# A change to a kernel

A Trainium2 kernel in raw Bass. Each change is traced through the code before it is run; then its result is given, and at the end why.

## The inputs

The reference program's inputs, by name, type and shape:

~~~text
L0_attn_x: float32 [4, 1024, 128]
L0_attn_w_down_q: float32 [64, 128]
L0_attn_w_down_kv: float32 [64, 128]
L0_attn_w_up_q: float32 [1024, 64]
L0_attn_w_up_k: float32 [1024, 64]
L0_attn_w_up_v: float32 [1024, 64]
L0_attn_w_out: float32 [128, 1024]
L0_attn_ln_scale: float32 [128]
L0_attn_ln_bias: float32 [128]
L0_ffn_router_kernel_DE: float32 [128, 8]
L0_ffn_kernel_gating_EDF: float32 [8, 128, 256]
L0_ffn_kernel_up_EDF: float32 [8, 128, 256]
L0_ffn_kernel_down_EFD: float32 [8, 256, 128]
~~~

## The kernel

This version passes the check below. Parts that the changes do not touch are left out, as marked.

~~~python
from contextlib import ExitStack
from itertools import count
import numpy as np
import concourse.bass as bass
from concourse import mybir
F32 = mybir.dt.float32
F32R = mybir.dt.float32r
F16 = mybir.dt.float16
BF16 = mybir.dt.bfloat16
U32 = mybir.dt.uint32
ALU = mybir.AluOpType
ACT = mybir.ActivationFunctionType
AX = mybir.AxisListType.X
P = 128
B, S, D = 4, 1024, 128
H, DH = 16, 64
E, F = 8, 256
# ... lines 18 to 20 left out
SCALE = 1.0 / 8.0
TILES = S // P
HALF = 512
CHUNKS = S // HALF
PAIRS = H // 2
STEPS = 16
FT = F // P
VW = 130
VLO = VW - DH
WBLOCKS = 5
GROUPS = PAIRS * B
LAST = GROUPS - 1
EXPERT_UNITS = CHUNKS * E
UNITS = B * EXPERT_UNITS
DOWN_LAG = 2
ADDS = E - 1
HALF_TILES = HALF // P
ROUTE = 17
ROUTE_PARTS = range(8)
FIRST_TURNED, SECOND_TURNED = 1, 4
PROJ = ((1, 0), (1, 1), (0, 0), (0, 1))
SCANS = 2 * TILES
SCORE_BANKS, JOB_BANKS = 3, 3
KEY_TILES = 2 * STEPS
# ... lines 45 to 52 left out
TURN_STEPS = (9, 1)
W_TURN_STEP, MIX_STEP, WEIGHTS_STEP = 10, 12, 9
# ... lines 55 to 61 stand in the diff
    return LAST_OUT_STEPS if g == LAST else OUT_STEPS
def jobs_in(g, s):
    jobs = []
    if g < LAST:
# ... lines 66 to 88 left out
FIRST_SIDES = [k for k in range(JOB_BANKS) if k != BANK_OF[("turn", LAST, 1)]]
# ... lines 90 to 92 left out
def program(nc, x, w_pairs, w_out, w_down, ln_scale, ln_bias, router, w_gate, w_up, w_dn,
            rope_cos, rope_sin, identity, expert_rows, expert_ids, out):
    with ExitStack() as ctx:
        def sb(name, shape, dt=F32, where=ctx):
            return where.enter_context(nc.sbuf_tensor(name, shape, dt))
        def sem(name):
            return ctx.enter_context(nc.semaphore(name))
        psum = ctx.enter_context(nc.psum_tensor("psum", [P, 8, HALF], F32))
        score_ps = [psum[:, i] for i in range(SCORE_BANKS)]
        bank = [psum[:, SCORE_BANKS + i] for i in range(JOB_BANKS)]
# ... lines 103 to 107 left out
        wrow_ps = psum[:, 4]
        down_ps = psum[:, 5]
        side_ps = [psum[:, 6 + i] for i in range(2)]
        first_ps = [bank[k] for k in FIRST_SIDES]
# ... lines 112 to 115 left out
        ident = sb("ident", [P, P])
# ... lines 117 to 120 left out
        x_front = raw_two[:].rearrange("p (t d) -> p t d", d=D)
        oacc = sb("oacc", [D, B, S])
        moments_x = sb("moments_x", [P, B * TILES, 2])
        rstd_x = sb("rstd_x", [P, B * TILES])
        stats = sb("stats", [P, B * TILES, 6])
# ... lines 126 to 133 stand in the diff
            cos_sb = sb1("cos_sb", [P, S])
            sin_sb = sb1("sin_sb", [P, S])
            c_both = [[sb1(f"c_both{i}{b}", [P, S], F16) for b in range(B)] for i in range(2)]
# ... lines 137 to 140 left out
            t_sin = [sb1(f"t_sin{i}", [P, HALF]) for i in range(2)]
# ... lines 142 to 201 left out
        hot_2 = sb("hot_2", [P, TILES, E])
        hot_w1 = sb("hot_w1", [P, TILES, E])
# ... lines 204 to 215 stand in the diff
        zT_hi = sb("zT_hi", [D, S], F32R)
        zT_lo = sb("zT_lo", [D, S], F32R)
        wg_hi = sb("wg_hi", [D, E * F], F32R)
        wg_lo = sb("wg_lo", [D, E * F], F32R)
        wu_hi = sb("wu_hi", [D, E * F], F32R)
# ... lines 221 to 229 stand in the diff
        wrow_sb = [sb(f"wrow_sb{i}", [P, HALF]) for i in range(2)]
        f_lo = [sb(f"f_lo{i}", [P, FT, HALF], F32R) for i in range(3)]
        weighed = [sb(f"weighed{i}", [D, HALF]) for i in range(2)]
        dT = [sb(f"dT{c}", [D, HALF]) for c in range(CHUNKS)]
        consts_in, tables_in, eps_set, fills_done = sem("consts_in"), sem("tables_in"), sem("eps_set"), sem("fills_done")
        x_in = [sem(f"x_in{b}") for b in range(B)]
        x_first, x_rest = sem("x_first"), sem("x_rest")
# ... lines 237 to 250 left out
        out_ready, attn_taken, aT_hi_done = sem("out_ready"), sem("attn_taken"), sem("aT_hi_done")
        out_copied, out_added = sem("out_copied"), sem("out_added")
# ... lines 253 to 257 left out
        scores_ready, probs_done = sem("scores_ready"), sem("probs_done")
        lo_dve, lo_pool = sem("lo_dve"), sem("lo_pool")
# ... lines 260 to 265 stand in the diff
        st_done, mv_done, dev_done, inv_done = (
            [sem(f"{name}{k}") for k in range(3)] for name in ("st_done", "mv_done", "dev_done", "inv_done"))
        z_done, nf_done = sem("z_done"), sem("nf_done")
        z_turned, z_copied, z_hi_done, z_lo_done = sem("z_turned"), sem("z_copied"), sem("z_hi_done"), sem("z_lo_done")
        logits_ready, route_dve, route_act = sem("logits_ready"), sem("route_dve"), sem("route_act")
        w_turned, wT_done = sem("w_turned"), sem("wT_done")
# ... lines 272 to 276 left out
        d_turned, d_taken, result_done, stored = sem("d_turned"), sem("d_taken"), sem("result_done"), sem("stored")
        experts = [(w_gate, wg_hi, wg_lo), (w_up, wu_hi, wu_lo), (w_dn, wn_hi, wn_lo)]
        first_consts = ((ident, identity), (scale_sb, ln_scale), (bias_sb, ln_bias), (wd_sb, w_down))
        tables = ((cos_sb, rope_cos), (sin_sb, rope_sin))
        FRONT_TILES = [slice(0, TILES), slice(TILES, B * TILES)]
# ... lines 282 to 288 stand in the diff
            return 2 * ((PAIRS - 1) * B + b + 1)
        def batch_of(t, b):
            return t[:, bass.ds(b * TILES, TILES), :]
        def in_dram(t, b):
            return t[bass.ds(b, 1)].rearrange("b (t p) d -> p (b t) d", p=P)
        @block.sync
        def _(sp):
            sp.dma_start(batch_of(x_front, 0), in_dram(x, 0)).then_inc(x_in[0], 16)
            for dst, src in first_consts:
                sp.dma_start(dst[:], src).then_inc(consts_in, 16)
            def load_blocks(pair):
                sp.dma_start(w_raw[:], w_pairs[bass.ds(pair, 1)].rearrange("a p c n -> p (a c) n")).then_inc(raw_in, 16)
            def load_output(pair):
                sp.dma_start(wo_raw[:], w_out[bass.ds(pair, 1)].rearrange("a p n -> (a p) n")).then_inc(wo_in, 16)
            load_blocks(0)
            load_output(0)
            for dst, src in tables:
                sp.dma_start(dst[:], src).then_inc(tables_in, 16)
            for b in range(1, B):
                sp.dma_start(batch_of(x_front, b), in_dram(x, b)).then_inc(x_in[b], 16)
            def put_latents(b):
                for part, (src, done) in enumerate(((c_hi, c_hi_done), (c_lo, c_lo_done))):
                    sp.wait_ge(done, b + 1)
# ... lines 312 to 366 left out
            for g in range(LAST):
# ... lines 368 to 382 left out
                if g < LAST - 1:
                    put_lone(g + 2)
                if g % B == 0 and g // B < PAIRS - 1:
                    sp.wait_ge(w_turned_ready, g // B + 1)
                    load_blocks(g // B + 1)
                    sp.wait_ge(mix_ready, g // B + 1)
                    load_output(g // B + 1)
            put_score(LAST, 1)
# ... lines 391 to 405 stand in the diff
            sp.wait_ge(stored, 16 * B)
        @block.tensor
        def _(pe):
            def free(before):
# ... lines 410 to 422 left out
                elif kind == "out":
                    pe.wait_ge(out_copied, 2 * n + (at + 1))
# ... lines 425 to 541 left out
            def turn_tokens(side, src, at, signal, banks=side_ps):
                for t in range(HALF_TILES):
                    mm = pe.transpose(banks[side][:, t * P:(t + 1) * P], src(at * HALF_TILES + t), ident[:])
                mm.then_inc(signal, 1)
            def channels(n):
                return lambda t: oacc[:, n, t * P:(t + 1) * P]
            def normed(t):
                return z_sb[:, t, :]
            def expert_sums(t):
                return dT[t // HALF_TILES][:, t % HALF_TILES * P:(t % HALF_TILES + 1) * P]
            def router_logits(n):
                pe.wait_ge(z_copied, CHUNKS * n + CHUNKS)
                for t in range(TILES):
                    mm = pe.matmul(sides(n)[0][:, t * E:(t + 1) * E], zT[:, t * P:(t + 1) * P], router_sb[:],
                                   start=True, stop=True)
# ... lines 557 to 563 stand in the diff
                for k, (w, z) in enumerate(((w_hi, zT_hi), (w_lo, zT_hi), (w_hi, zT_lo))):
                    mm = pe.matmul(dst, w[:, f0:f0 + P], z[:, c * HALF:(c + 1) * HALF], start=k == 0, stop=k == 2)
                return mm
            def gate(unit):
                b, u = divmod(unit, EXPERT_UNITS)
# ... lines 569 to 573 left out
                for ft in range(FT):
                    mm = hidden(gate_ps[:, ft, :], wg_hi, wg_lo, e, ft, c)
                mm.then_inc(gate_ready, 1)
            def up(unit):
# ... lines 578 to 580 left out
                for ft in range(FT):
                    mm = hidden(up_ps[:, ft, :], wu_hi, wu_lo, e, ft, c)
                mm.then_inc(up_ready, 1)
# ... lines 584 to 592 left out
            def down(unit):
# ... lines 594 to 599 left out
                for ft in range(FT):
                    w0 = (e * FT + ft) * D
                    for k, (w, f) in enumerate(((wn_hi, f_hi), (wn_lo, f_hi), (wn_hi, f_lo))):
                        mm = pe.matmul(down_ps, w[:, w0:w0 + D], f[unit % 3][:, ft, :],
                                       start=ft == 0 and k == 0, stop=ft == FT - 1 and k == 2)
                mm.then_inc(down_done, 1)
            def beside_unit(b, u):
                n = b + 1
                front = n < B
# ... lines 609 to 614 left out
                if u in (FIRST_TURNED, SECOND_TURNED):
# ... lines 616 to 618 left out
                    elif u >= DOWN_LAG:
                        pe.wait_ge(wrow_done, EXPERT_UNITS * b + u - DOWN_LAG + 1)
                    else:
                        pe.wait_ge(wrow_done, EXPERT_UNITS * b + u - DOWN_LAG + 1)
# ... lines 623 to 657 stand in the diff
            def first_input(s):
                if s == 1:
# ... lines 660 to 674 stand in the diff
                pe.wait_ge(n_ready[b], 1)
                if b:
                    pe.wait_ge(h_done, b)
                for t in range(TILES):
                    mm = pe.transpose(flat(turn_ps)[:, t * P:(t + 1) * P], n_front[1 - b % 2][:, t, :], ident[:])
                mm.then_inc(n_turned, 1)
            def latents(b):
# ... lines 682 to 684 left out
                for c in range(CHUNKS):
                    mm = pe.matmul(latent_ps[:, c, :], wd_sb[:], hT[:, c * HALF:(c + 1) * HALF], start=True, stop=True)
                mm.then_inc(c_ready, 1)
                if b:
                    pe.wait_ge(cv_done, b)
                for t in range(TILES):
                    mm = pe.matmul(rows_ps[:, t * DH:(t + 1) * DH], hT[:, t * P:(t + 1) * P], wd_sb[:, DH:P],
                                   start=True, stop=True)
                mm.then_inc(rows_ready, 1)
# ... lines 694 to 747 left out
        def _(act):
# ... lines 749 to 806 left out
            def copy_projected(m, c, src=None):
                act.wait_ge(out_ready, 4 * m + (c + 3))
                act.activation(o_part[c][:], bank[BANK_OF[("out", m, c)]] if src is None else src, ACT.Copy).then_inc(out_copied, 1)
            def exponent(g, s, i):
                tile = 2 * s + i
                act.wait_ge(scores_ready, g * KEY_TILES + (tile + 1))
                act.activation(probs[s % 4][:, i, :], score_ps[tile % SCORE_BANKS], ACT.Exp,
                               scale=SCALE).then_inc(probs_done, 1)
            def deviations(k, n):
                act.wait_ge(mv_done[k], n + 1)
                act.activation(ln_dev[k][:], ln_mv[k][:, :, 1], ACT.Sqrt, bias=eps[:]).then_inc(dev_done[k], 1)
            def copy_input(n, c):
                act.wait_ge(z_turned, CHUNKS * n + (c + 1))
                act.activation(zT[:, c * HALF:(c + 1) * HALF], sides(n)[c], ACT.Copy).then_inc(z_copied, 1)
            def split_input(n, c):
                cols = slice(c * HALF, (c + 1) * HALF)
                act.wait_ge(z_copied, CHUNKS * n + 2)
                act.activation(zT_hi[:, cols], zT[:, cols], ACT.Copy).then_inc(z_hi_done, 1)
            def router_exp(n):
                act.wait_ge(route_dve, ROUTE * n + 2)
                act.activation(lexp[:], lg[:], ACT.Exp).then_inc(route_act, 1)
            def chosen_exp(n):
                act.wait_ge(route_dve, ROUTE * n + 7)
# ... lines 830 to 846 stand in the diff
                    act.wait_ge(fuse_done, unit - 1)
                act.activation(act_sb[unit % 2][:], gate_ps, ACT.Silu).then_inc(act_done, 1)
            def high(unit):
# ... lines 850 to 852 left out
                act.activation(f_hi[unit % 3][:], fuse[unit % 2][:], ACT.Copy).then_inc(f_hi_done, 1)
            def copy_weights(unit):
# ... lines 855 to 857 left out
                act.activation(wrow_sb[unit % 2][:], wrow_ps, ACT.Copy).then_inc(wrow_done, 1)
            def beside_unit(b, u):
                n = b + 1
                front = n < B
                if b == 0 and u == 0:
                    for c in range(CHUNKS):
                        split_attention(LAST, c, last_ps[c])
# ... lines 865 to 895 stand in the diff
                act.activation(experts[k][1][:], stage[k], ACT.Copy).then_inc(stage_hi, 1)
            def first_input(s):
                if s in (2, 6):
                    split_expert_weights(s // 6)
                if s == OUTPUT_NORM:
# ... lines 901 to 914 stand in the diff
                    if g < LAST:
# ... lines 916 to 963 left out
            act.wait_ge(c_in, 64 * B)
# ... lines 965 to 971 stand in the diff
                    activate(unit + 1)
                if unit >= DOWN_LAG:
                    copy_weights(unit - DOWN_LAG)
# ... lines 975 to 981 stand in the diff
        @block.vector
        def _(dve):
# ... lines 984 to 987 left out
            def split_output(pair):
                dve.wait_ge(wo_hi_done, pair + 1)
                dve.tensor_tensor(wo_lo[:], bank[BANK_OF[("mix", pair, 0)]][:, 0:D], wo_hi[:], ALU.subtract).then_inc(wo_done, 1)
# ... lines 991 to 994 left out
            def normalise(src, dst, means, inverse, tiles=range(TILES)):
                for t in tiles:
                    last = dve.tensor_scalar(dst[:, t, :], src[:, t, :], means[:, t, 0:1], inverse[:, t:t + 1],
                                             ALU.subtract, ALU.mult)
                return last
            def front_moments(k):
                tiles = range(B * TILES)[FRONT_TILES[k]]
                for t in tiles:
                    if t % TILES == 0:
                        dve.wait_ge(x_in[t // TILES], 16)
                    last = dve.bn_stats(stats[:, t, :], x_front[:, t, :])
                last.then_inc(ln_stats, 1)
                dve.wait_ge(ln_stats, k + 1)
                for t in tiles:
                    last = dve.bn_aggr(moments_x[:, t, :], stats[:, t, :])
# ... lines 1010 to 1061 left out
            def low(g, s):
                dve.wait_ge(probs_done, g * KEY_TILES + (2 * s + 2))
# ... lines 1064 to 1072 left out
            def normalise_values(g, half):
# ... lines 1074 to 1078 left out
                dve.tensor_tensor(attn[:, qh * 4:(qh + 1) * 4, h * DH:(h + 1) * DH], acc[:, :, 0:DH],
                                  o_rden[half % 2][:].unsqueeze(2).to_broadcast([P, 4, DH]),
                                  ALU.mult).then_inc(o_done, 1)
            def add_residual(n, half):
                dve.wait_ge(o_turned, CHUNKS * n + (half + 1))
                x1 = batch_of(x_all, n)
                for t in half_of(half):
# ... lines 1086 to 1098 stand in the diff
                    last = dve.bn_stats(ln_st[k][:, t, :], src[:, t, :])
                if half:
                    last.then_inc(st_done[k], 1)
            def means_of(k, n):
                dve.wait_ge(st_done[k], n + 1)
                standing()
                for t in range(TILES):
                    last = dve.bn_aggr(ln_mv[k][:, t, :], ln_st[k][:, t, :])
                last.then_inc(mv_done[k], 1)
            def inverses(k, n):
                dve.wait_ge(dev_done[k], n + 1)
                if k == 2 and n:
                    dve.wait_ge(nf_done, n)
                dve.reciprocal(ln_inv[k][:], ln_dev[k][:]).then_inc(inv_done[k], 1)
            def output_shift(n):
                dve.wait_ge(inv_done[2], 3 * n + 1)
                dve.scalar_tensor_tensor(out=out_shift[:], in0=ln_mv[2][:, :, 0], scalar=-1.0, in1=ln_inv[2][:],
                                         op0=ALU.mult, op1=ALU.mult).then_inc(inv_done[2], 1)
                dve.wait_ge(inv_done[2], 3 * n + 2)
                dve.wait_ge(x_shift_done, n + 1)
# ... lines 1119 to 1138 stand in the diff
                dve.tensor_tensor(zT_lo[:, cols], zT[:, cols], zT_hi[:, cols], ALU.subtract).then_inc(z_lo_done, 1)
            def over(t):
                return t.unsqueeze(2).to_broadcast([P, TILES, E])
            def route(n, part):
                def step(ins, k):
                    ins.then_inc(route_dve, 1)
                    dve.wait_ge(route_dve, ROUTE * n + k)
                if part == 0:
                    dve.wait_ge(logits_ready, n + 1)
                    logits = sides(n)[0][:, 0:TILES * E].rearrange("p (t e) -> p t e", e=E)
                    step(dve.tensor_reduce(lmax[:], logits, AX, ALU.max), 1)
                    step(dve.tensor_tensor(lg[:], logits, over(lmax[:]), ALU.subtract), 2)
                elif part == 1:
                    dve.wait_ge(route_act, 2 * n + 1)
                    step(dve.tensor_reduce(lsum[:], lexp[:], AX, ALU.add), 3)
                    step(dve.reciprocal(lrec[:], lsum[:]), 4)
                elif part == 2:
                    step(dve.tensor_tensor(pr[:], lexp[:], over(lrec[:]), ALU.mult), 5)
                    standing()
                    for t in range(TILES):
                        last = dve.max(top[:, t, :], pr[:, t, :])
                    step(last, 6)
                elif part == 3:
                    step(dve.tensor_tensor(gap[:], top[:, :, 1], top[:, :, 0], ALU.subtract), 7)
                    standing()
                    for t in range(TILES):
                        last = dve.max_index(top_at[:, t, :], top[:, t, :], pr[:, t, :])
                    step(last, 8)
                elif part == 4:
                    step(dve.tensor_copy(top_f[:], top_at[:]), 9)
                    dve.tensor_tensor(hot_1[:], ids_sb[:], over(top_f[:, :, 0]), ALU.is_equal)
                    step(dve.tensor_tensor(hot_2[:], ids_sb[:], over(top_f[:, :, 1]), ALU.is_equal), 10)
                elif part == 5:
                    dve.wait_ge(route_act, 2 * n + 2)
                    step(dve.tensor_scalar(eden[:], egap[:], 1.0, None, ALU.add), 11)
                    step(dve.reciprocal(w_1[:], eden[:]), 12)
                elif part == 6:
                    step(dve.tensor_tensor(w_2[:], egap[:], w_1[:], ALU.mult), 13)
                    dve.tensor_tensor(hot_w1[:], hot_1[:], over(w_1[:]), ALU.mult)
                    step(dve.tensor_tensor(hot_w2[:], hot_2[:], over(w_2[:]), ALU.mult), 14)
# ... lines 1179 to 1184 stand in the diff
                dve.wait_ge(up_ready, unit + 1)
                dve.wait_ge(act_done, unit + 1)
                if unit >= 2:
                    dve.wait_ge(f_lo_done, unit - 1)
                dve.tensor_tensor(fuse[unit % 2][:], up_ps, act_sb[unit % 2][:], ALU.mult).then_inc(fuse_done, 1)
            def scale(unit):
# ... lines 1191 to 1196 left out
                    dve.wait_ge(summed, sums_added(unit - 2))
                dst = weighed[unit % 2] if e else dT[chunk % CHUNKS]
# ... lines 1199 to 1207 stand in the diff
                front = n < B
# ... lines 1209 to 1267 stand in the diff
                dve.tensor_tensor(lo[:], stage[k], hi[:], ALU.subtract).then_inc(stage_lo, 1)
            def first_input(s):
                if s == 2:
                    dve.wait_ge(x_first, 16)
                    for half in range(CHUNKS):
                        add_residual(0, half)
                if s == 3:
                    for half in range(CHUNKS):
                        statistics(0, 0, res_sb, half)
                    means_of(0, 0)
                if s == OUTPUT_NORM:
# ... lines 1279 to 1304 stand in the diff
                    if g and s == TURN_STEPS[1]:
                        take_maxima(g, 1)
                    if g < LAST:
# ... lines 1308 to 1326 left out
            normalise(x_front, n_front[1], moments_x, rstd_y, range(TILES)).then_inc(n_ready[0], 1)
# ... lines 1328 to 1361 left out
            for g in range(LAST):
                attend(g)
# ... lines 1364 to 1370 stand in the diff
                lagged(LAST, s, True)
            for unit in range(UNITS + DOWN_LAG):
                if unit < UNITS:
                    combine(unit)
                if unit >= DOWN_LAG:
# ... lines 1376 to 1384 stand in the diff
        @block.gpsimd
        def _(pool):
            def rope_add(n, j):
                a, t = PROJ[j]
                pool.wait_ge(swap_in[j % 2], 32 * (2 * n + j // 2 + 1))
                part = rot[a][:, t * HALF:(t + 1) * HALF]
                pool.tensor_tensor(part, part, t_swapped[j % 2][:], ALU.subtract).then_inc(rope_sum, 1)
# ... lines 1392 to 1395 left out
            def low(g, s):
                pool.wait_ge(probs_done, g * KEY_TILES + (2 * s + 2))
# ... lines 1398 to 1401 left out
            def add_projected(m, b, c):
                total = oacc[:, b, c * HALF:(c + 1) * HALF]
# ... lines 1404 to 1409 stand in the diff
                    elif s == 0 and g:
                        low(g - 1, STEPS - 1)
# ... lines 1412 to 1414 left out
                    if g < LAST - 1:
# ... lines 1416 to 1420 left out
            fills = [(q_lone[p][h][(1 - h) * DH:(2 - h) * DH, :], 0.0) for p in range(2) for h in range(2)]
# ... lines 1422 to 1427 stand in the diff
                if k:
                    pool.wait_ge(fills_done, k)
                pool.memset(where, value).then_inc(fills_done, 1)
# ... lines 1431 to 1444 left out
            def add_output(n):
                x1 = batch_of(x_all, n)
                pool.wait_ge(nf_done, n + 1)
                pool.tensor_tensor(x1, x1, nf_sb[:], ALU.add).then_inc(result_done, 1)
            def low_hidden(unit):
                pool.wait_ge(f_hi_done, unit + 1)
                if unit == 0:
                    pool.wait_ge(out_ready, 4 * LAST + CHUNKS)
                if unit == 1:
                    pool.wait_ge(out_added, 2 * GROUPS)
                pool.tensor_tensor(f_lo[unit % 3][:], fuse[unit % 2][:], f_hi[unit % 3][:].bitcast(F32),
                                   ALU.subtract).then_inc(f_lo_done, 1)
            def add_sums(unit):
# ... lines 1458 to 1461 left out
                pool.tensor_tensor(total[:], total[:], weighed[unit % 2][:], ALU.add).then_inc(summed, 1)
            for unit in range(UNITS + DOWN_LAG):
                if unit >= DOWN_LAG and (unit - DOWN_LAG) % E:
                    add_sums(unit - DOWN_LAG)
                if unit == 1:
                    for c in range(CHUNKS):
# ... lines 1468 to 1476 stand in the diff
    angles = np.outer(np.arange(S, dtype=np.float32), inv_freq)
    cos = np.concatenate([np.cos(angles), np.cos(angles)], -1)[:, ::2]
    sin = np.concatenate([np.sin(angles), np.sin(angles)], -1)[:, ::2]
    cos = np.repeat(cos, 2, axis=1)
    sin = np.stack([-sin, sin], axis=-1).reshape(S, DH)
# ... lines 1482 to 1521 left out
~~~

## The check

Each version is built for the chip and then run in the instruction-level simulator with its race detector on. The run must end, and the outputs must be finite and agree with the reference within bounds. A version can fail by a data race, a semaphore race, a deadlock, NaN or inf, wrong values, a read of memory that it has not written, or a refusal by the build. The simulator fills memory that was never written with NaN and refuses most reads of bytes that still belong to an earlier tile.

## Change 1, to the kernel above

~~~diff
--- before.py
+++ after.py
@@ -55,7 +55,7 @@
 DVE_STEPS = (2, 4, 6, 8, 10, 12)
 POOL_STEPS = tuple(s for s in range(STEPS) if s not in DVE_STEPS)
 OUTPUT_NORM, INPUT_NORM, INPUT_TURN = 5, 9, 11
-FILLS = 16
+FILLS = 17
 def attn_steps(g):
     return LAST_ATTN_STEPS if g == LAST else ATTN_STEPS
 def out_steps(g):
@@ -126,8 +126,8 @@
         sdev = sb("sdev", [P, B * TILES])
         res_sb = sb("res_sb", [P, TILES, D])
         x_all = sb("x_all", [P, B * TILES, D])
-        rows_in = sb("rows_in", [2 * E, E * P])
-        rows_r = sb("rows_r", [2 * E, E * P], F32R)
+        rows_in = sb("rows_in", [P, E * P])
+        rows_r = sb("rows_r", [P, E * P], F32R)
         with ExitStack() as phase:
             def sb1(name, shape, dt=F32):
                 return sb(name, shape, dt, phase)
@@ -204,12 +204,13 @@
         hot_w2 = sb("hot_w2", [P, TILES, E])
         wfull = sb("wfull", [P, TILES, E])
         w_high = sb("w_high", [P, TILES, E], F32R)
-        w_both = sb("w_both", [P, TILES, 2 * E])
+        w_both = sb("w_both", [P, TILES, P])
         ln_st = [sb(f"ln_st{k}", [P, TILES, 6]) for k in range(3)]
         ln_mv = [sb(f"ln_mv{k}", [P, TILES, 2]) for k in range(3)]
         ln_dev = [sb(f"ln_dev{k}", [P, TILES]) for k in range(3)]
         ln_inv = [sb(f"ln_inv{k}", [P, TILES]) for k in range(3)]
         out_shift = sb("out_shift", [P, TILES])
+        z_shift = sb("z_shift", [P, TILES])
         x_shift = [sb(f"x_shift{b}", [P, TILES]) for b in range(B)]
         z_sb = sb("z_sb", [P, TILES, D])
         zT = sb("zT", [D, S])
@@ -221,9 +222,9 @@
         wu_lo = sb("wu_lo", [D, E * F], F32R)
         wn_hi = sb("wn_hi", [P, E * FT * D], F32R)
         wn_lo = sb("wn_lo", [P, E * FT * D], F32R)
-        moe_sb = [sb(f"moe_sb{i}", [P, TILES, D]) for i in range(2)]
+        moe_sb = sb("moe_sb", [P, TILES, D])
         nf_sb = sb("nf_sb", [P, TILES, D])
-        wT = sb("wT", [2 * E, S], F32R)
+        wT = sb("wT", [P, S], F32R)
         act_sb = [sb(f"act_sb{i}", [P, FT, HALF]) for i in range(2)]
         fuse = [sb(f"fuse{i}", [P, FT, HALF]) for i in range(2)]
         f_hi = [sb(f"f_hi{i}", [P, FT, HALF], F32R) for i in range(3)]
@@ -260,6 +261,8 @@
         pv_done, o_recip, o_done = sem("pv_done"), sem("o_recip"), sem("o_done")
         o_turned, res_done, x1_done, x_shift_done = (
             sem("o_turned"), sem("res_done"), sem("x1_done"), sem("x_shift_done"))
+        res_scaled = sem("res_scaled")
+        pads_set = sem("pads_set")
         econsts_in, rows_loaded, rows_done = sem("econsts_in"), sem("rows_loaded"), sem("rows_done")
         stage_in = [sem(f"stage_in{i}") for i in range(3)]
         stage_hi, stage_lo, down_lo = sem("stage_hi"), sem("stage_lo"), sem("down_lo")
@@ -282,7 +285,7 @@
         expert_consts = ((router_sb, router), (ids_sb, expert_ids))
         block = ctx.enter_context(nc.Block())
         def sides(n):
-            return first_ps if isinstance(n, int) and n == 0 else side_ps
+            return first_ps if n == 0 else side_ps
         def sums_added(unit):
             return ADDS * (unit // E) + unit % E
         def outputs_added(b):
@@ -391,15 +394,15 @@
             put_rows(LAST, 1)
             sp.wait_ge(pv_done, STEPS * LAST)
             sp.dma_start(batch_of(x_all, 0), in_dram(x, 0)).then_inc(x_first, 16)
+            for b in range(1, B):
+                sp.dma_start(batch_of(x_all, b), in_dram(x, b)).then_inc(x_rest, 16)
             for dst, src in expert_consts:
                 sp.dma_start(dst[:], src).then_inc(econsts_in, 16)
             sp.wait_ge(stage_lo, 1)
             sp.dma_start(stage[2], experts[2][0]).then_inc(stage_in[2], 16)
-            sp.wait_ge(scores_ready, KEY_TILES * LAST + KEY_TILES // 2 + 1)
-            for b in range(1, B):
-                sp.dma_start(batch_of(x_all, b), in_dram(x, b)).then_inc(x_rest, 16)
             sp.wait_ge(scores_ready, KEY_TILES * PAIRS * B)
-            sp.dma_start(rows_in[:], expert_rows).then_inc(rows_loaded, 16)
+            sp.wait_ge(fills_done, FILLS)
+            sp.dma_start(rows_in[0:2 * E, :], expert_rows).then_inc(rows_loaded, 16)
             for b in range(B):
                 sp.wait_ge(result_done, b + 1)
                 sp.dma_start(in_dram(out, b), batch_of(x_all, b)).then_inc(stored, 16)
@@ -557,7 +560,7 @@
                 mm.then_inc(logits_ready, 1)
             def turn_routing(b, c):
                 for t in range(HALF_TILES):
-                    mm = pe.transpose(wrow_ps[0:2 * E, t * P:(t + 1) * P], w_both[:, c * HALF_TILES + t, :], ident[:])
+                    mm = pe.transpose(wrow_ps[:, t * P:(t + 1) * P], w_both[:, c * HALF_TILES + t, :], ident[:])
                 mm.then_inc(w_turned, 1)
             def hidden(dst, w_hi, w_lo, e, ft, c):
                 f0 = e * F + ft * P
@@ -623,35 +626,37 @@
                     if c == 0:
                         pe.wait_ge(route_dve, ROUTE * b + ROUTE)
                     turn_routing(b, c)
-                if u == 2 and front:
+                m = b + 2
+                if u == 2 and m < B:
                     if b == 0:
                         pe.wait_ge(out_copied, 2 * GROUPS)
                     else:
                         pe.wait_ge(d_taken, CHUNKS * b - 1)
-                    pe.wait_ge(out_added, outputs_added(n))
+                    pe.wait_ge(out_added, outputs_added(m))
                     for half in range(CHUNKS):
-                        turn_tokens(half, channels(n), half, o_turned)
+                        turn_tokens(half, channels(m), half, o_turned)
                 if u == 4 and b:
-                    pe.wait_ge(res_done, CHUNKS * n + 2) if front else pe.wait_ge(d_taken, CHUNKS * b - 1)
+                    pe.wait_ge(res_done, CHUNKS * m + 2) if m < B else pe.wait_ge(d_taken, CHUNKS * b - 1)
                     pe.wait_ge(summed, ADDS * CHUNKS * b)
                     turn_tokens(1, expert_sums, 1, d_turned)
-                if u == 10 and front:
-                    pe.wait_ge(res_done, CHUNKS * n + 1)
+                if u == 5 and front:
+                    if m < B:
+                        pe.wait_ge(res_done, CHUNKS * m + 1)
                     pe.wait_ge(z_done, CHUNKS * n + 1)
                     turn_tokens(0, normed, 0, z_turned)
-                if u == 11 and front:
+                if u == 6 and front:
+                    if m < B:
+                        pe.wait_ge(res_done, CHUNKS * m + 2)
                     if b:
                         pe.wait_ge(d_taken, CHUNKS * b)
-                    else:
-                        pe.wait_ge(res_done, CHUNKS * n + 2)
                     pe.wait_ge(z_done, CHUNKS * n + 2)
                     turn_tokens(1, normed, 1, z_turned)
-                if u == 12 and front:
+                if u == 8 and front:
                     router_logits(n)
-                if u == 13:
+                if u == 11:
                     if front:
                         pe.wait_ge(z_copied, CHUNKS * n + 2)
-                    else:
+                    elif b:
                         pe.wait_ge(d_taken, CHUNKS * b)
                     pe.wait_ge(summed, ADDS * (CHUNKS * b + 1))
                     turn_tokens(1, expert_sums, 0, d_turned)
@@ -660,15 +665,19 @@
                     pe.wait_ge(out_added, outputs_added(0))
                     for half in range(CHUNKS):
                         turn_tokens(half, channels(0), half, o_turned, first_ps)
-                if s == 5:
+                if s == 7:
                     pe.wait_ge(res_done, CHUNKS)
-                if s == INPUT_TURN:
+                    pe.wait_ge(out_added, outputs_added(1))
+                    for half in range(CHUNKS):
+                        turn_tokens(half, channels(1), half, o_turned, first_ps)
+                if s == INPUT_TURN + 1:
+                    pe.wait_ge(res_done, 2 * CHUNKS)
                     pe.wait_ge(out_copied, 2 * LAST)
                     pe.wait_ge(z_done, 1)
                     turn_tokens(0, normed, 0, z_turned, first_ps)
                     pe.wait_ge(z_done, 2)
                     turn_tokens(1, normed, 1, z_turned, first_ps)
-                if s == INPUT_TURN + 2:
+                if s == INPUT_TURN + 3:
                     pe.wait_ge(econsts_in, 16 * len(expert_consts))
                     router_logits(0)
             def turn_batch(b):
@@ -830,17 +839,24 @@
                 act.activation(egap[:], gap[:], ACT.Exp).then_inc(route_act, 1)
             def copy_routing(b, c):
                 act.wait_ge(w_turned, CHUNKS * b + (c + 1))
-                act.activation(wT[:, c * HALF:(c + 1) * HALF], wrow_ps[0:2 * E, :], ACT.Copy).then_inc(wT_done, 1)
+                act.activation(wT[:, c * HALF:(c + 1) * HALF], wrow_ps, ACT.Copy).then_inc(wT_done, 1)
             def normalise_output(n, half):
                 if not half:
                     act.wait_ge(inv_done[2], 3 * n + 3)
                     if n:
                         act.wait_ge(result_done, n)
                 for t in range(half * HALF_TILES, (half + 1) * HALF_TILES):
-                    last = act.activation(nf_sb[:, t, :], moe_sb[n % 2][:, t, :], ACT.Identity, scale=ln_inv[2][:, t:t + 1],
+                    last = act.activation(nf_sb[:, t, :], moe_sb[:, t, :], ACT.Identity, scale=ln_inv[2][:, t:t + 1],
                                           bias=out_shift[:, t:t + 1])
                 if half:
                     last.then_inc(nf_done, 1)
+            def normalise_input(n, half):
+                if not half:
+                    act.wait_ge(inv_done[1], 2 * n + 2)
+                for t in range(half * HALF_TILES, (half + 1) * HALF_TILES):
+                    last = act.activation(z_sb[:, t, :], x_all[:, n * TILES + t, :], ACT.Identity,
+                                          scale=ln_inv[1][:, t:t + 1], bias=z_shift[:, t:t + 1])
+                last.then_inc(z_done, 1)
             def activate(unit):
                 act.wait_ge(gate_ready, unit + 1)
                 if unit >= 2:
@@ -865,31 +881,32 @@
                 if b == 0 and u == 1:
                     for c in range(CHUNKS):
                         copy_projected(LAST, c, last_ps[CHUNKS + c])
+                m = b + 2
                 if u == 0:
                     if b:
                         act.wait_ge(up_ready, EXPERT_UNITS * b)
                     split_input(b, 1)
-                    if b >= 2:
-                        normalise_output(b - 2, 1)
                 if u in (FIRST_TURNED, SECOND_TURNED):
                     copy_routing(b, int(u == SECOND_TURNED))
-                if u == 5 and front:
-                    deviations(0, n)
+                if u == 1 and front:
+                    deviations(1, n)
+                if u in (3, 4) and front:
+                    normalise_input(n, u - 3)
+                if u in (6, 7) and front:
+                    copy_input(n, u - 6)
+                if u == 8:
+                    if b:
+                        deviations(2, b - 1)
+                    if m < B:
+                        deviations(0, m)
                 if u == 9 and front:
-                    deviations(1, n)
-                if u in (11, 12) and front:
-                    copy_input(n, u - 11)
-                if u == 12 and front:
                     act.wait_ge(up_ready, EXPERT_UNITS * b + E)
                     split_input(n, 0)
-                if u == 13:
-                    if b:
-                        deviations(2, b - 1)
-                    if front:
-                        router_exp(n)
-                if u == 14 and b:
-                    normalise_output(b - 1, 0)
-                if u == 15 and front:
+                if u == 10 and front:
+                    router_exp(n)
+                if u in (11, 12) and b:
+                    normalise_output(b - 1, u - 11)
+                if u == 13 and front:
                     chosen_exp(n)
             def split_expert_weights(k):
                 act.wait_ge(stage_in[k], 16)
@@ -901,14 +918,14 @@
                     deviations(0, 0)
                 if s == INPUT_NORM:
                     deviations(1, 0)
-                if s == INPUT_TURN + 1:
+                    deviations(0, 1)
+                if s == INPUT_TURN:
+                    for half in range(CHUNKS):
+                        normalise_input(0, half)
+                if s == INPUT_TURN + 2:
                     for c in range(CHUNKS):
                         copy_input(0, c)
                     split_input(0, 0)
-                if s == INPUT_TURN + 3:
-                    router_exp(0)
-                if s == INPUT_TURN + 4:
-                    chosen_exp(0)
             def attend(g, beside=None):
                 for s in range(STEPS):
                     exponent(g, s, 0)
@@ -965,7 +982,9 @@
             for g in range(LAST):
                 attend(g)
             attend(LAST, first_input)
+            router_exp(0)
             split_expert_weights(2)
+            chosen_exp(0)
             activate(0)
             for unit in range(UNITS + DOWN_LAG):
                 if unit + 1 < UNITS:
@@ -975,7 +994,6 @@
                 if unit < UNITS:
                     high(unit)
                     beside_unit(*divmod(unit, EXPERT_UNITS))
-            normalise_output(B - 2, 1)
             deviations(2, B - 1)
             for half in range(CHUNKS):
                 normalise_output(B - 1, half)
@@ -1086,13 +1104,13 @@
                     at = n * TILES + t
                     last = dve.scalar_tensor_tensor(
                         out=res_sb[:, t, :], in0=x1[:, t, :], scalar=rstd_x[:, at:at + 1],
-                        in1=sides(n)[half][:, t % HALF_TILES * P:(t % HALF_TILES + 1) * P], op0=ALU.mult, op1=ALU.add)
+                        in1=(first_ps if n < 2 else side_ps)[half][:, t % HALF_TILES * P:(t % HALF_TILES + 1) * P], op0=ALU.mult, op1=ALU.add)
                 last.then_inc(res_done, 1)
             def statistics(k, n, src, half):
                 if k == 0:
                     dve.wait_ge(res_done, CHUNKS * n + (half + 1))
                 if k == 1:
-                    dve.wait_ge(x1_done, CHUNKS * n + (half + 1))
+                    dve.wait_ge(x1_done, n + 1)
                 if k == 2:
                     dve.wait_ge(d_taken, CHUNKS * n + (half + 1))
                 for t in range(half * HALF_TILES, (half + 1) * HALF_TILES):
@@ -1119,20 +1137,19 @@
                 dve.tensor_tensor(out_shift[:], out_shift[:], x_shift[n][:], ALU.subtract).then_inc(inv_done[2], 1)
             def half_of(half):
                 return range(half * HALF_TILES, (half + 1) * HALF_TILES)
-            def add_tokens(n, half):
-                if not half:
-                    dve.wait_ge(inv_done[0], n + 1)
+            def add_tokens(n):
+                dve.wait_ge(inv_done[0], n + 1)
+                dve.tensor_tensor(res_sb[:], res_sb[:], ln_inv[0][:].unsqueeze(2).to_broadcast([P, TILES, D]),
+                                  ALU.mult).then_inc(res_scaled, 1)
                 x1 = batch_of(x_all, n)
-                for t in half_of(half):
-                    last = dve.scalar_tensor_tensor(out=x1[:, t, :], in0=res_sb[:, t, :], scalar=ln_inv[0][:, t:t + 1],
-                                                    in1=x1[:, t, :], op0=ALU.mult, op1=ALU.add)
-                last.then_inc(x1_done, 1)
+                dve.wait_ge(res_scaled, n + 1)
+                dve.tensor_tensor(x1, x1, res_sb[:], ALU.add).then_inc(x1_done, 1)
+            def input_shift(n):
+                dve.wait_ge(inv_done[1], 2 * n + 1)
+                dve.scalar_tensor_tensor(out=z_shift[:], in0=ln_mv[1][:, :, 0], scalar=-1.0, in1=ln_inv[1][:],
+                                         op0=ALU.mult, op1=ALU.mult).then_inc(inv_done[1], 1)
             def token_shift(n):
                 dve.tensor_tensor(x_shift[n][:], ln_mv[0][:, :, 0], ln_inv[0][:], ALU.mult).then_inc(x_shift_done, 1)
-            def normalise_input(n, half):
-                if not half:
-                    dve.wait_ge(inv_done[1], n + 1)
-                normalise(batch_of(x_all, n), z_sb, ln_mv[1], ln_inv[1], half_of(half)).then_inc(z_done, 1)
             def low_input(n, c):
                 cols = slice(c * HALF, (c + 1) * HALF)
                 dve.wait_ge(z_hi_done, CHUNKS * n + (c + 1))
@@ -1179,6 +1196,8 @@
                 else:
                     step(dve.tensor_tensor(wfull[:], hot_w1[:], hot_w2[:], ALU.add), 15)
                     step(dve.tensor_copy(w_high[:], wfull[:]), 16)
+                    if n == 0:
+                        dve.wait_ge(pads_set, 1)
                     dve.tensor_copy(w_both[:, :, 0:E], w_high[:].bitcast(F32))
                     step(dve.tensor_tensor(w_both[:, :, E:2 * E], wfull[:], w_high[:].bitcast(F32), ALU.subtract), ROUTE)
             def combine(unit):
@@ -1199,9 +1218,9 @@
                 dve.tensor_tensor(dst[:], down_ps, wrow_sb[unit % 2][:], ALU.mult).then_inc(scaled, 1)
             def take_sums(b, c):
                 dve.wait_ge(d_turned, CHUNKS * b + (c + 1))
-                if b >= 2 and c == 0:
-                    dve.wait_ge(nf_done, b - 1)
-                dve.tensor_copy(moe_sb[b % 2][:, c * HALF_TILES:(c + 1) * HALF_TILES, :].rearrange("p t d -> p (t d)"),
+                if b and c == 0:
+                    dve.wait_ge(nf_done, b)
+                dve.tensor_copy(moe_sb[:, c * HALF_TILES:(c + 1) * HALF_TILES, :].rearrange("p t d -> p (t d)"),
                                 side_ps[1]).then_inc(d_taken, 1)
             def beside_unit(b, u):
                 n = b + 1
@@ -1209,59 +1228,61 @@
                 if b == 0 and u == 0:
                     for c in range(CHUNKS):
                         split_attention(LAST, c, last_ps[c])
+                m = b + 2
                 if u == 0:
                     low_input(b, 1)
-                    if b:
-                        for part in ROUTE_PARTS[4:]:
-                            route(b, part)
-                if u == 1 and b:
-                    statistics(2, b - 1, moe_sb[(b - 1) % 2], 0)
-                if u == 3 and front:
                     if b == 0:
-                        dve.wait_ge(x_rest, 16 * (B - 1))
+                        means_of(1, 1)
+                if u == 2 and front:
+                    inverses(1, n)
+                    input_shift(n)
+                if u == 3 and m < B:
                     for half in range(CHUNKS):
-                        add_residual(n, half)
-                if u == 4 and front:
+                        add_residual(m, half)
+                if u == 4 and m < B:
                     for half in range(CHUNKS):
-                        statistics(0, n, res_sb, half)
+                        statistics(0, m, res_sb, half)
                 if u == 5:
-                    if front:
-                        means_of(0, n)
+                    if m < B:
+                        means_of(0, m)
                     if b:
                         take_sums(b - 1, 1)
-                if u == 6 and front:
-                    inverses(0, n)
-                    add_tokens(n, 0)
-                if u == 7 and front:
-                    add_tokens(n, 1)
-                    token_shift(n)
-                if u == 8 and front:
+                if u == 6 and b:
                     for half in range(CHUNKS):
-                        statistics(1, n, batch_of(x_all, n), half)
+                        statistics(2, b - 1, moe_sb, half)
+                if u == 7 and b:
+                    means_of(2, b - 1)
                 if u == 9:
-                    if front:
-                        means_of(1, n)
-                    if b:
-                        statistics(2, b - 1, moe_sb[(b - 1) % 2], 1)
-                if u in (10, 11) and front:
-                    if u == 10:
-                        inverses(1, n)
-                    normalise_input(n, u - 10)
-                if u == 12 and b:
-                    means_of(2, b - 1)
-                if u == 13 and front:
-                    low_input(n, 0)
-                    route(n, 0)
-                if u == 14:
                     if b:
                         inverses(2, b - 1)
                         output_shift(b - 1)
+                    if m < B:
+                        inverses(0, m)
+                        token_shift(m)
+                    if front:
+                        route(n, 0)
+                if u == 10 and m < B:
+                    add_tokens(m)
+                if u == 11 and front:
+                    route(n, 1)
+                    route(n, 2)
+                if u == 12:
                     take_sums(b, 0)
                     if front:
-                        route(n, 1)
+                        route(n, 3)
+                if u == 13 and m < B:
+                    for half in range(CHUNKS):
+                        statistics(1, m, batch_of(x_all, m), half)
+                if u == 14:
+                    if front:
+                        route(n, 4)
+                        route(n, 5)
+                    if m < B:
+                        means_of(1, m)
                 if u == 15 and front:
-                    route(n, 2)
-                    route(n, 3)
+                    low_input(n, 0)
+                    route(n, 6)
+                    route(n, 7)
             def low_weights(k):
                 hi, lo = experts[k][1:]
                 dve.wait_ge(stage_hi, k + 1)
@@ -1279,26 +1300,33 @@
                     low_weights(0)
                 if s == OUTPUT_NORM + 1:
                     inverses(0, 0)
-                    for half in range(CHUNKS):
-                        add_tokens(0, half)
                     token_shift(0)
+                    add_tokens(0)
                 if s == OUTPUT_NORM + 2:
                     for half in range(CHUNKS):
                         statistics(1, 0, batch_of(x_all, 0), half)
                     means_of(1, 0)
+                if s == OUTPUT_NORM + 3:
+                    dve.wait_ge(x_rest, 16 * (B - 1))
+                    for half in range(CHUNKS):
+                        add_residual(1, half)
+                        statistics(0, 1, res_sb, half)
+                    means_of(0, 1)
                 if s == INPUT_NORM:
                     low_weights(1)
                 if s == INPUT_NORM + 1:
                     inverses(1, 0)
+                    input_shift(0)
+                if s == INPUT_TURN + 1:
+                    inverses(0, 1)
+                    token_shift(1)
+                    add_tokens(1)
                     for half in range(CHUNKS):
-                        normalise_input(0, half)
-                if s == INPUT_TURN + 2:
+                        statistics(1, 1, batch_of(x_all, 1), half)
+                if s == INPUT_TURN + 3:
                     low_input(0, 0)
-                if s == INPUT_TURN + 3:
+                if s == INPUT_TURN + 4:
                     route(0, 0)
-                if s == INPUT_TURN + 4:
-                    for part in range(1, 4):
-                        route(0, part)
             def attend(g, beside=None):
                 for s in range(STEPS):
                     lagged(g, s, g > 0)
@@ -1364,7 +1392,7 @@
             attend(LAST, first_input)
             for s in (STEPS, STEPS + 3):
                 if s > STEPS:
-                    for part in ROUTE_PARTS[4:]:
+                    for part in ROUTE_PARTS[1:]:
                         route(0, part)
                     dve.wait_ge(rows_loaded, 16)
                     dve.tensor_copy(rows_r[:], rows_in[:]).then_inc(rows_done, 1)
@@ -1376,9 +1404,9 @@
                     scale(unit - DOWN_LAG)
                 if unit < UNITS:
                     beside_unit(*divmod(unit, EXPERT_UNITS))
-            statistics(2, B - 1, moe_sb[(B - 1) % 2], 0)
+            statistics(2, B - 1, moe_sb, 0)
             take_sums(B - 1, 1)
-            statistics(2, B - 1, moe_sb[(B - 1) % 2], 1)
+            statistics(2, B - 1, moe_sb, 1)
             means_of(2, B - 1)
             inverses(2, B - 1)
             output_shift(B - 1)
@@ -1404,6 +1432,8 @@
                 pool.wait_ge(out_copied, 2 * m + (c + 1))
                 pool.tensor_tensor(total, total, o_part[c][:], ALU.add).then_inc(out_added, 1)
             def attend(g):
+                if g == LAST:
+                    pool.memset(w_both[:], 0.0).then_inc(pads_set, 1)
                 for s in range(STEPS):
                     if s - 1 in POOL_STEPS:
                         low(g, s - 1)
@@ -1422,6 +1452,7 @@
             fills += [(k_ones[h][DH:DH + 1, :], 1.0) for h in range(2)]
             fills += [(wv_turned[:], 0.0)]
             fills += [(cv[b][:, :, DH + k:DH + k + 1], 1.0 - k) for b in range(B) for k in range(2)]
+            fills += [(rows_in[:], 0.0)]
             fills += [(oacc[:].rearrange("p b n -> p (b n)"), 0.0)]
             assert len(fills) == FILLS
             for k, (where, value) in enumerate(fills):
@@ -1468,9 +1499,8 @@
                         add_projected(LAST, B - 1, c)
                 if unit < UNITS:
                     low_hidden(unit)
-                if unit // EXPERT_UNITS >= 2 and unit % EXPERT_UNITS == 1 and unit < UNITS:
-                    add_output(unit // EXPERT_UNITS - 2)
-            add_output(B - 2)
+                if unit >= EXPERT_UNITS and unit % EXPERT_UNITS == 13:
+                    add_output(unit // EXPERT_UNITS - 1)
             add_output(B - 1)
 def rope_tables():
     inv_freq = 1.0 / ROPE_BASE ** (np.arange(0, DH, 2, dtype=np.float32) / DH)
~~~

### Trace

1. The hunks in order.
- FILLS goes from 16 to 17.
- `rows_in`, `rows_r`, `wT` get 128 partitions; `w_both` becomes `[P, TILES, P]`; `moe_sb` becomes one buffer; `z_shift` is new.
- Semaphores `res_scaled` and `pads_set` are new.
- `sides` loses its type test.
- SP loads x for batches 1 to 3 earlier, waits on `fills_done`, and loads 16 rows of `rows_in`.
- PE turns whole `w_both` tiles; the residual turn moves two batches ahead, with batch 1 in `first_ps`.
- ACT takes over `normalise_input`; the unit schedule moves.
- DVE: `add_tokens` becomes two tensor ops, `input_shift` is new, and `token_shift` moves before `add_tokens`. Routing moves.
- Pool zeroes `w_both` at `g == LAST`, fills `rows_in`, and moves `add_output`.

2. Space. `w_both` grows from 8·16·4 = 512 to 8·128·4 = 4096 bytes per partition, +3584. `moe_sb` loses one 8·128·4 = 4096. `z_shift` adds 32. `rows_in`, `rows_r` and `wT` grow only in partitions, and the allocator reserves those bytes on all 128 anyway. The net is −480 bytes, so space is no obstacle.

3. Fills. One entry is added and FILLS is 17, so `assert len(fills) == FILLS` holds if the base had 16, as it did. `oacc` stays last. `sp.wait_ge(fills_done, FILLS)` orders the zeroing of `rows_in` before the 16-row DMA. Rows 16 to 127 are zeros, `rows_r` copies all of it after `rows_loaded`, and so no unwritten byte is read there.

4. `w_both` padding. Columns 16 to 127 come from the Pool memset, and `pads_set` is incremented once. DVE at `n == 0` waits `pads_set >= 1` before writing columns 0 to 15; PE turns only after `ROUTE*b + ROUTE`. The write/read order closes. Could the memset touch bytes of the closed `phase` stack? `w_both` is allocated at the outer indent, after `phase`, so it may lie over tensors such as `cos_sb`. Which ones, and what Pool has waited for by then, stand in left-out lines. That question stays open and carries no verdict.

5. `inv_done[1]`. `inverses(1, n)` gives 2n+1 and `input_shift(n)` waits for 2n+1 and gives 2n+2; ACT waits for 2n+2. For n = 0: 1 and 2, at s = 10, with ACT at s = 11. For n = 1: 3 and 4, at u = 2, with ACT at u = 3. For n = 3: 7 and 8. The values match. `scalar_tensor_tensor` on `ln_mv[1]` and `ln_inv[1]` is the same form as `output_shift`.

6. `add_tokens`. The first product writes `res_sb` and increments `res_scaled`; `dve.wait_ge(res_scaled, n + 1)` comes before the second op reads it. The calls run n = 0 (s = 6), 1 (s = 12), 2 and 3 (u = 10 of b = 0, 1), so the counts are 1 to 4. It begins with `dve.wait_ge(inv_done[0], n + 1)`, and `x1_done` now rises once per batch, matching `n + 1` in `statistics`.

7. `token_shift`, which changed place. Its body is `dve.tensor_tensor(x_shift[n][:], ln_mv[0][:, :, 0], ln_inv[0][:], ALU.mult)`, with no wait. Who writes `ln_inv[0]`? `inverses(0, n)` ends with `dve.reciprocal(ln_inv[k][:], ln_dev[k][:]).then_inc(inv_done[k], 1)` and no wait after it. At s = OUTPUT_NORM + 1 = 6 the new order is `inverses(0, 0)`, `token_shift(0)`, `add_tokens(0)`.
 In the former order `add_tokens(0, 0)` came between them and waited `inv_done[0] >= 1`; that wait covered `token_shift` as well. Now it stands after the read.

8. Does the engine's own order close that? The reciprocal and the multiply are adjacent on the VectorE queue. The Trainium skill's VectorE page says that the per-op DRAIN does not make a same-engine read-after-write safe without a semaphore; stale reads were measured between consecutive ops. Here the reader follows the writer at once, on the same 8 columns per partition. The surrounding code agrees: `output_shift` waits on `inv_done[2]` for its own engine's reciprocal, `route` waits after each `step`, and `add_tokens` waits on `res_scaled`.

9. Is there any other wait between them? `inverses` waits `dev_done[0]` before the reciprocal, which concerns only its input; the `k == 2` branch does not apply. At s = 12 the pair is `inverses(0, 1)`, `token_shift(1)`. At u = 9 it is `inverses(0, m)`, `token_shift(m)` with m = 2 and 3. All four batches have the unordered read, and no schedule of the other engines removes it.

10. Remaining places. `res_sb` for batch 1 is written at s = 8, after `add_tokens(0)` at s = 6. PE at s = 7 waits `res_done >= 2` before reusing `first_ps`, and at s = 12 it waits for 4 before the input turn.
 `moe_sb` as a single buffer: `take_sums(b, 0)` at u = 12 waits `nf_done >= b`, reached by `normalise_output(b - 1, 1)` on ACT at u = 12, which needs `high(12)` and thus `combine(12)`, already issued by DVE. No cycle shows.
 Pool `add_output` runs at units 29, 45 and 61 for batches 0, 1, 2, then 3 at the end; SP's waits on `result_done` match.

11. `z_sb` on ACT: `normalise_input(n)` overwrites it after ACT's own `copy_input(n - 1)` waited `z_turned`, so the transposes had read it. That closes.

12. Weighing. The certain fault is step 7: `token_shift` reads `ln_inv[0]` right behind its writer on VectorE with nothing ordering the two, first at s = 6 of the last group. The open overlay question of step 4 would, if real, also be unordered access, perhaps earlier. The forecast is that the race detector will report a data race. What could spare the version is only a detector that accepts adjacent VectorE ops as ordered.

Verdict before the run: it fails with a data race (chance of passing: 8 in 100).

### Result

The version failed with a data race.

~~~text
PsumBankConflict: PSUM bank conflict (core 0): PE WRITE(psum) and the earlier Activation READ(psum) both use PSUM bank 3, partitions 0-31, and nothing orders them: the earlier instruction is Activation instruction #1835 and engine PE is only synchronized with Activation instructions through #1832.
Prior Instruction I-27655 : ACT Activation wait:S[out_ready]>=122 out=[dt.float16@aT_hi_set+512:[[1024, 128], [1, 512]]] in=[dt.float32@psum_set+1536:[[4096, 128], [1, 512]], 0, 1, 0] func=ActivationFunctionType.Copy  update:S[aT_hi_done]++1
Current Instruction I-21003 :  PE Matmult wait:S[out_added]>=60 out=[dt.float32@psum_set+1536:[[4096, 128], [1, 128]]] in=[dt.float32@ident_set:[[128, 128], [1, 128]], dt.float32@oacc_set+1024:[[4096, 128], [1, 128]]] start_tensor_calc=True stop_tensor_calc=True is_transpose=True tile_size=(128, 128) tile_position=(0, 0) 
~~~

## Trying a fix

The message names a PE transpose of batch 1 (`oacc_set+1024`, `out_added` >= 60 = `outputs_added(1)`) writing bank 3 at s = 7. ACT instruction #1835 reads that bank for `aT_hi` after `out_ready` >= 122 = 4*30 + 2, likely group 30's second attention half; PE has seen only #1832. The base released `first_ps` at s = 5 and reclaimed it at `INPUT_TURN` after `out_copied` >= 2 * LAST; the new s = 7 borrow lacks that wait. Group 30's projections likely follow s = 7, so waiting there could deadlock. The repair restores the s = 5 release, turns batch 1 at s = 11 behind the proven wait, and moves its consumers later. `token_shift` also gets the missing `inv_done[0]` wait of step 7.

~~~diff
--- before.py
+++ after.py
@@ -666,17 +666,18 @@
                     for half in range(CHUNKS):
                         turn_tokens(half, channels(0), half, o_turned, first_ps)
-                if s == 7:
+                if s == 5:
                     pe.wait_ge(res_done, CHUNKS)
+                if s == INPUT_TURN:
+                    pe.wait_ge(out_copied, 2 * LAST)
                     pe.wait_ge(out_added, outputs_added(1))
                     for half in range(CHUNKS):
                         turn_tokens(half, channels(1), half, o_turned, first_ps)
-                if s == INPUT_TURN + 1:
+                if s == INPUT_TURN + 2:
                     pe.wait_ge(res_done, 2 * CHUNKS)
-                    pe.wait_ge(out_copied, 2 * LAST)
                     pe.wait_ge(z_done, 1)
                     turn_tokens(0, normed, 0, z_turned, first_ps)
                     pe.wait_ge(z_done, 2)
                     turn_tokens(1, normed, 1, z_turned, first_ps)
-                if s == INPUT_TURN + 3:
+                if s == INPUT_TURN + 4:
                     pe.wait_ge(econsts_in, 16 * len(expert_consts))
                     router_logits(0)
@@ -919,9 +920,10 @@
                 if s == INPUT_NORM:
                     deviations(1, 0)
-                    deviations(0, 1)
                 if s == INPUT_TURN:
                     for half in range(CHUNKS):
                         normalise_input(0, half)
                 if s == INPUT_TURN + 2:
+                    deviations(0, 1)
+                if s == INPUT_TURN + 3:
                     for c in range(CHUNKS):
                         copy_input(0, c)
@@ -1150,4 +1152,5 @@
                                          op0=ALU.mult, op1=ALU.mult).then_inc(inv_done[1], 1)
             def token_shift(n):
+                dve.wait_ge(inv_done[0], n + 1)
                 dve.tensor_tensor(x_shift[n][:], ln_mv[0][:, :, 0], ln_inv[0][:], ALU.mult).then_inc(x_shift_done, 1)
             def low_input(n, c):
@@ -1307,5 +1310,5 @@
                         statistics(1, 0, batch_of(x_all, 0), half)
                     means_of(1, 0)
-                if s == OUTPUT_NORM + 3:
+                if s == INPUT_TURN + 1:
                     dve.wait_ge(x_rest, 16 * (B - 1))
                     for half in range(CHUNKS):
@@ -1318,5 +1321,5 @@
                     inverses(1, 0)
                     input_shift(0)
-                if s == INPUT_TURN + 1:
+                if s == INPUT_TURN + 3:
                     inverses(0, 1)
                     token_shift(1)
@@ -1324,7 +1327,6 @@
                     for half in range(CHUNKS):
                         statistics(1, 1, batch_of(x_all, 1), half)
-                if s == INPUT_TURN + 3:
+                if s == INPUT_TURN + 4:
                     low_input(0, 0)
-                if s == INPUT_TURN + 4:
                     route(0, 0)
             def attend(g, beside=None):
~~~

At s = 11 the wait for 62 copies covers the earlier users of both borrowed banks, as it did in the base. DVE adds at 12, PE turns the input at 13, ACT copies at 14, and PE makes logits at 15, read by DVE at 15. Counts stay the same. The risks are a cycle through left-out step order in the last group, and a later race in the unit schedule or around the zeroing of `w_both` that this stop hid. Chance of passing: 60 in 100.

The patched version deadlocked.

~~~text
DeadlockException: Deadlock detected!
simulate(): machine quiescent with 5 timeline(s) still parked — deadlock:
  Core 0: DVE waits for PE, PE waits for DVE.
  Core 0: DVE is stuck at I-32905 (EventSemaphore, just before kernel.py:1211): up_ready (Sem214) is 15 and must be >= 16. PE I-21805 (Matmult, kernel.py:568) would add 1, but comes 12 instructions after I-21792, where PE is stuck; 48 more instructions would add to it.
  Core 0: PE is stuck at I-21792 (EventSemaphore, just before kernel.py:568): z_lo_done (Sem206) is 2 and must be >= 3. DVE I-32912 (TensorTensor, kernel.py:1159) would add 1, but comes 4 instructions after I-32905, where DVE is stuck; 5 more instructions would add to it.
[cut]
~~~

### A second try, on top of the first

The first fault is gone: the run passes the attention phase and all of batch 0's earlier units, and another fault of the change that the race hid now shows. DVE waits in `combine(15)` for `up_ready` >= 16. PE, 12 matmuls before that increment, waits for `z_lo_done` >= 3: those are the six of `gate(16)` and the six of `up(15)`, so PE issues the gate of unit 16 first. Batch 0 gave two increments; the third is `low_input(1, 0)`, which the change moved from u == 13 to u == 15, behind `combine(15)`. Neither side can go on, and each next batch would repeat it. With PE's order kept and `low_input` left in DVE's `beside_unit`, a repair must give the increment no later than u == 14. The base's place, u == 13, follows ACT's `split_input(n, 0)` at u == 9.

~~~diff
--- before.py
+++ after.py
@@ -1274,4 +1274,6 @@
                     if front:
                         route(n, 3)
+                if u == 13 and front:
+                    low_input(n, 0)
                 if u == 13 and m < B:
                     for half in range(CHUNKS):
@@ -1284,5 +1286,4 @@
                         means_of(1, m)
                 if u == 15 and front:
-                    low_input(n, 0)
                     route(n, 6)
                     route(n, 7)
~~~

`low_input(n, 0)` at u == 13 needs only the rounded half from u == 9, and the half of `zT_lo` it overwrites was last read by `up` of u == 7. Its increment then precedes `combine(15)`, so `gate(16)` and its counterparts at units 32 and 48 can start, with the same totals. The remaining risk is a race or wait in the rebuilt schedule of batches 1 to 3, around `moe_sb`, `side_ps` and `d_taken`, which no run has reached. Chance of passing: 77 in 100.

The patched version passed the check.

The pass confirms both patches together; no hunk was tested alone, and the patched version was not run on a chip. It cures the faults. It gives up the early turn of batch 1, now at s = 11, and `low_input` at u == 15; u == 14 was another place. That waiting at s = 7 could deadlock was a guess at left-out lines. That the wait for 62 copies also covers ACT #1835 rests on the left-out order of ACT's work in a group; the pass agrees with it. The "12 matmuls" are "12 instructions" in the message; splitting them six and six is inferred.

## Why change 1 failed

The rule, that a PE write and an ACT read of one bank and quadrant must be ordered, comes from the message and the Trainium skill's PSUM page. Before the change `pe.wait_ge(out_copied, 2 * LAST)` stood before the next turn into these banks. A chip would be harmed wherever the accesses overlap: that page reports `PSUM_COLLISION` and wrong reads.

The second fault's rule: an increment that PE needs before `up(15)` must not stand behind a DVE wait for `up(15)`.

The trace in hindsight. The outcome was reached by a wrong cause: steps 7 to 9 found `token_shift`, and the message names a PSUM bank conflict.

Step 12 is false in "What could spare the version is only a detector that accepts adjacent VectorE ops as ordered": the bank conflict stops the version either way. Step 10 stopped at "PE at s = 7 waits `res_done >= 2` before reusing `first_ps`"; that wait concerns DVE's reads of the residual turn, not ACT's read of job 30. No step followed `low_input` to u == 15, the place of the deadlock.

No run confirms or clears the `token_shift` race: the first stopped at the bank conflict, and the later two had the wait in `token_shift`. The VectorE page supports it. Step 4's overlay doubt rested on left-out lines; the patched version keeps that memset and passed with the race detector on, which reported no race there.

To carry over. When a new matmul or transpose is placed into PSUM banks that other jobs share, name every other engine that last read or wrote each bank and check that a wait covers that job's number, not just an earlier job's. When a step moves later in a schedule, check that what waits for it is not issued ahead of what it now stands behind.
